# A change to a kernel

A Trainium2 kernel in raw Bass. Each change is traced through the code before it is run; then its result is given, and at the end why.

## The inputs

The reference program's inputs, by name, type and shape:

~~~text
r_dense_t: float32 [512, 256]
ids: int32 [512, 26]
tbl_0: float32 [125000, 64]
tbl_1: float32 [125000, 64]
tbl_2: float32 [12500, 64]
tbl_3: float32 [12500, 64]
tbl_4: float32 [125000, 64]
tbl_5: float32 [12500, 64]
tbl_6: float32 [12500, 64]
tbl_7: float32 [1000, 64]
tbl_8: float32 [12500, 64]
tbl_9: float32 [1250, 64]
tbl_10: float32 [12500, 64]
tbl_11: float32 [1000, 64]
tbl_12: float32 [12500, 64]
tbl_13: float32 [1000, 64]
tbl_14: float32 [1250, 64]
tbl_15: float32 [1250, 64]
tbl_16: float32 [1250, 64]
tbl_17: float32 [12500, 64]
tbl_18: float32 [1250, 64]
tbl_19: float32 [1000, 64]
tbl_20: float32 [1250, 64]
tbl_21: float32 [1000, 64]
tbl_22: float32 [1000, 64]
tbl_23: float32 [1250, 64]
tbl_24: float32 [1000, 64]
tbl_25: float32 [1250, 64]
W_top1: float32 [768, 512]
b_top1: float32 [512]
W_top2: float32 [512, 256]
b_top2: float32 [256]
W_top3: float32 [256, 1]
L0_rec_Wd: float32 [128, 256]
L0_rec_gd: float32 [128]
L0_rec_bd: float32 [128]
L0_rec_Ws: float32 [128, 64]
L0_rec_gs: float32 [128]
L0_rec_bs: float32 [128]
L0_rec_Wsi: float32 [32, 26]
L0_rec_gsi: float32 [32]
L0_rec_bsi: float32 [32]
L0_rec_Wl: float32 [512, 528]
L0_rec_gl: float32 [512]
L0_rec_bl: float32 [512]
~~~

## The kernel

This version passes the check below. Parts that the changes do not touch are left out, as marked.

~~~python
from contextlib import ExitStack
import concourse.bass as bass
import numpy as np
from concourse import mybir
F32 = mybir.dt.float32
F32R = mybir.dt.float32r
U32 = mybir.dt.uint32
ALU = mybir.AluOpType
ACT = mybir.ActivationFunctionType
AX = mybir.AxisListType
P = 128
B, N_TBL, D, E, PROJ = 512, 26, 64, 128, 32
VOCAB = [125000, 125000, 12500, 12500, 125000, 12500, 12500, 1000, 12500, 1250, 12500, 1000, 12500,
         1000, 1250, 1250, 1250, 12500, 1250, 1000, 1250, 1000, 1000, 1250, 1000, 1250]
MAXD, USED, D_DENSE = 512, 384, 256
H1, H2 = 512, 256
EPS = 1e-5
CHUNK = 64
NC = B // CHUNK
TILES = CHUNK * N_TBL // P
WIN = 16
NW = CHUNK // WIN
NG = WIN // 4
BLK = 128
NK = B // BLK
TOUCH = 6
C = PROJ + 2
WRAP = PROJ // 2
ROW = PROJ + WRAP
FEAT5 = ROW + PROJ
ONE = PROJ + 1
NQ = 4
QT = PROJ // NQ
PAIRS = [[0, 1], [2, 3], [4], [5, 6]]
NPAIR = 7
NBUF = 4
GROUP = [(0, 8), (8, TILES)]
SHIFT_ROWS = slice(D, D + 3)
def first_sample(t):
    return P * t // N_TBL
def pieces(w):
    out = []
    for t in range(TILES):
        lo, hi = first_sample(t), (P * t + P - 1) // N_TBL + 1
        a, b = max(lo, WIN * w), min(hi, WIN * (w + 1))
        if a < b:
            out.append((t, a - WIN * w, b - a, a - lo))
    return out
def tower(nc, tables, ids, base, consts, wst, wsi_rows, gs, bs, gsi_pairs, gsi, bsi, wlt, wlx,
          dense_t, wdt, gd, bd, gl, bl, w1, b1, w2, b2, w3, out):
    ctx = ExitStack()
    with ctx:
        def sb(name, shape, dt=F32):
            return ctx.enter_context(nc.sbuf_tensor(name, shape, dt))
        def sem(name):
            return ctx.enter_context(nc.semaphore(name))
# ... lines 57 to 59 left out
        NCONST = P + TILES * TOUCH + 2 * NQ * FEAT5 + 4
        const_sb = sb("const_sb", [P, NCONST])
        ident = const_sb[:, 0:P]
# ... lines 63 to 91 left out
        wlc = sb("wlc", [P, NQ, MAXD])
# ... lines 93 to 95 left out
        mm = sb("mm", [P, NQ, FEAT5])
        mmx = sb("mmx", [PROJ, FEAT5])
        mt = sb("mt", [P, NQ, FEAT5])
        wl5 = sb("wl5", [FEAT5, MAXD])
        dn = sb("dn", [P, 2, B])
        wd_sb = sb("wd_sb", [P, 2, E])
        wdc = sb("wdc", [P, 2, E])
        vec = sb("vec", [P, 2 + 3 + 3 + 4 + 2 + 2])
        gd_c, bd_c = vec[:, 0:1], vec[:, 1:2]
        gl_c, bl_c = vec[:, 2:5], vec[:, 5:8]
        b1_c, b2_c, w3_c = vec[:, 8:12], vec[:, 12:14], vec[:, 14:16]
        w1_sb = sb("w1_sb", [P, 5, H1])
        w2_sb = sb("w2_sb", [P, 4, H2])
# ... lines 109 to 113 left out
        xsq = sb("xsq", [P, B])
# ... lines 115 to 131 left out
        sd = sb("sd", [P, 2, WIN])
        r2 = sb("r2", [P, 2, WIN])
        T = sb("T", [P, 2, CHUNK, C])
        zs = sb("zs", [P, BLK // 4, C])
        ZT = sb("ZT", [P, ROW * (C + 1)])
        zt = ZT[:, 0:ROW * C].rearrange("p (c q) -> p c q", c=C)
        zp = sb("zp", [P, PROJ, WRAP])
        zf = sb("zf", [P, NQ + 1, BLK])
# ... lines 140 to 142 left out
        zn = sb("zn", [P, 3, BLK])
        h1d = sb("h1d", [P, 4, B])
        h1s = sb("h1s", [P, 4, BLK])
        h1 = sb("h1", [P, 4, BLK])
        h2 = sb("h2", [P, 2, BLK])
        y_sb = sb("y_sb", [1, B])
        ps = ctx.enter_context(nc.psum_tensor("ps", [P, 8, 512], F32))
# ... lines 150 to 152 left out
        vp = [ps[:, 4, :], ps[:, 5, :]]
        gp = ps[:, 6, :]
        fp = ps[:, 7, :]
        hd_bank = [up[0], up[1], gp, fp]
        GPW = NG * C
        ld_ids, ld_const, ld_ws, ld_wsi, ld_x, ld_dense, ld_vec, ld_wl, ld_top = [
            sem(n) for n in ("ld_ids", "ld_const", "ld_ws", "ld_wsi", "ld_x", "ld_dense", "ld_vec", "ld_wl", "ld_top")]
        gath = [[sem(f"gath{a}_{i}") for i in range(NPAIR)] for a in range(NBUF)]
        prep = sem("prep")
        idx_ok, wc_ok, mix_ok, wd_ok, fill_ok, m_ok = [
            sem(n) for n in ("idx_ok", "wc_ok", "mix_ok", "wd_ok", "fill_ok", "m_ok")]
        p_wce, p_gram, p_sw, p_x, p_xv, p_s, p_w5 = [
            sem(n) for n in ("p_wce", "p_gram", "p_sw", "p_x", "p_xv", "p_s", "p_w5")]
        a_wce, a_gram, a_sw, a_xsq, a_xsd, a_s, a_w5 = [
            sem(n) for n in ("a_wce", "a_gram", "a_sw", "a_xsq", "a_xsd", "a_s", "a_w5")]
        xt_ok, cf_ok, wlc_ok, wl_ok, es_hi_ok, es2_ok, u2_ok = [
            sem(n) for n in ("xt_ok", "cf_ok", "wlc_ok", "wl_ok", "es_hi_ok", "es2_ok", "u2_ok")]
        et_t, et_c, q_done, qe_done, var_ok, std_ok, rstd_ok, es_ok = [
            sem(n) for n in ("et_t", "et_c", "q_done", "qe_done", "var_ok", "std_ok", "rstd_ok", "es_ok")]
        u_done, u_copied, v_done, sq_ok, ss_ok, sd_ok, r2_ok, t_ok = [
            sem(n) for n in ("u_done", "u_copied", "v_done", "sq_ok", "ss_ok", "sd_ok", "r2_ok", "t_ok")]
        x_in, g_done, g_copied, zt_ok, zw_ok, f_t, f_c, f5_t, f5_ok = [
            sem(n) for n in ("x_in", "g_done", "g_copied", "zt_ok", "zw_ok", "f_t", "f_c", "f5_t", "f5_ok")]
        o_done, o_ss, o_sd, o_r, on_ok, z_t, z_c = [
            sem(n) for n in ("o_done", "o_ss", "o_sd", "o_r", "on_ok", "z_t", "z_c")]
        hd_done, hd_ok, m1_done, hs_ok, h1_ok, m2_done, h2_ok, m3_done, y_ok, out_ok = [
            sem(n) for n in ("hd_done", "hd_ok", "m1_done", "hs_ok", "h1_ok", "m2_done", "h2_ok", "m3_done", "y_ok", "out_ok")]
        LC = 5
        LV, LG = LC + 1, LC + 3
        SLOTS = NC * NW + LG + 11
        WL_SLOTS = [4, 5, 6, 8, 10]
        W5_SLOT = 12
        N = NC * NW
        def block_at(n, d):
            k, r = divmod(n - d - (2 * NW + LG), 2 * NW)
            return k if r == 0 and 0 <= k < NK else None
        block = ctx.enter_context(nc.Block())
        @block.sync
        def _(sp):
            sp.dma_start(ids_sb[:, :], ids).then_inc(ld_ids, 16)
            sp.dma_start(base_sb[:, :], base).then_inc(ld_ids, 16)
# ... lines 194 to 219 left out
        def _(pool):
            pool.wait_ge(idx_ok, 1)
            for c in range(NC):
                if c >= NBUF:
                    pool.wait_ge(es_ok, 2 * (c - NBUF + 1))
                for t in range(TILES):
                    at = c * TILES + t
                    nc.gpsimd.indirect_dma_start(
                        emb[:, c % NBUF, t, :], None, tables,
                        bass.IndirectOffsetOnAxis(ap=idx[:, at:at + 1], axis=0),
                    ).then_inc(gath[c % NBUF][t // 2], 16)
        @block.vector
        def _(dve):
            step = [0]
            def link(ins):
                step[0] += 1
                ins.then_inc(prep, 1)
                dve.wait_ge(prep, step[0])
            def centre(dst, src, total, shape, n):
                link(nc.vector.tensor_reduce(total, src, AX.X, ALU.add))
                link(nc.vector.scalar_tensor_tensor(
                    out=dst, in0=total.unsqueeze(len(shape) - 1).broadcast_to(shape), scalar=-1.0 / n,
                    in1=src, op0=ALU.mult, op1=ALU.add))
# ... lines 243 to 274 left out
            def three_rows(dst, parts, hi, a):
                link(nc.vector.tensor_copy(hi[SHIFT_ROWS, :], parts[SHIFT_ROWS, 0, :]))
                link(nc.vector.tensor_tensor(parts[SHIFT_ROWS, 1, :], parts[SHIFT_ROWS, 0, :],
                                             hi[SHIFT_ROWS, :].bitcast(F32), ALU.subtract))
                link(nc.vector.tensor_scalar(parts[SHIFT_ROWS, 2, :], parts[SHIFT_ROWS, 1, :], pick[:, a + 1:a + 2],
                                             None, ALU.mult))
                link(nc.vector.scalar_tensor_tensor(
                    out=dst, in0=hi[SHIFT_ROWS, :].bitcast(F32), scalar=pick[:, a:a + 1],
                    in1=parts[SHIFT_ROWS, 2, :], op0=ALU.mult, op1=ALU.add))
# ... lines 284 to 289 left out
            def finish_x():
                dve.wait_ge(ld_vec, 32)
                dve.wait_ge(a_xsd, 1)
                link(nc.vector.reciprocal(xr[:, :], xsd[:, :]))
                link(nc.vector.tensor_tensor(xn[:, :], vp[0], xr[:, :], ALU.mult))
                nc.vector.tensor_scalar(xt[:, :], xn[:, :], gd_c, bd_c, ALU.mult, ALU.add).then_inc(xt_ok, 1)
            def pair_coefficients():
                dve.wait_ge(ld_wl, 80)
                gq, gpr, bq, bp = (pp_sb[:, i, :] for i in range(4))
                nc.vector.tensor_tensor(cf[:, 0, :], gq, gpr, ALU.mult).then_inc(cf_ok, 1)
                link(nc.vector.tensor_tensor(cf[:, 1, :], gq, bp, ALU.mult))
                link(nc.vector.tensor_tensor(cf[:, 2, :], gpr, bq, ALU.mult))
                link(nc.vector.scalar_tensor_tensor(out=cf[:, 3, :], in0=bq, scalar=float(E), in1=bp,
                                                    op0=ALU.mult, op1=ALU.mult))
                link(nc.vector.tensor_tensor(
                    mt[:, :, :], hot_q, cf[:, 1, :].unsqueeze(2).broadcast_to([P, NQ, FEAT5]), ALU.mult))
                link(nc.vector.tensor_tensor(
                    mm[:, :, :], hot_p, cf[:, 2, :].unsqueeze(2).broadcast_to([P, NQ, FEAT5]), ALU.mult))
                link(nc.vector.tensor_tensor(mm[:, :, :], mm[:, :, :], mt[:, :, :], ALU.add))
                link(nc.vector.tensor_copy(mm[:, :, ONE], cf[:, 3, :]))
                link(nc.vector.tensor_scalar(mmx[:, :], const_sb[0:PROJ, 0:FEAT5], gsi_sb[:, :], None, ALU.mult))
                nc.vector.tensor_copy(mmx[:, PROJ:PROJ + 1], bsi_sb[:, :]).then_inc(m_ok, 1)
            def row_statistics(c, a):
                t0, t1 = GROUP[a]
                g = 2 * c + a + 1
                dve.wait_ge(q_done, g)
                nc.vector.tensor_tensor(qe[:, 0:t1 - t0, :], qp[:, 0:t1 - t0, :], emb[:, c % NBUF, t0:t1, :],
                                        ALU.mult).then_inc(qe_done, 1)
                dve.wait_ge(qe_done, g)
                nc.vector.tensor_reduce(var[:, t0:t1], qe[:, 0:t1 - t0, :], AX.X, ALU.add).then_inc(var_ok, 1)
            def scale_rows(c, a):
                t0, t1 = GROUP[a]
                g = 2 * c + a + 1
                dve.wait_ge(std_ok, g)
                nc.vector.reciprocal(rstd[:, t0:t1], std[:, t0:t1]).then_inc(rstd_ok, 1)
                dve.wait_ge(rstd_ok, g)
                nc.vector.tensor_tensor(
                    es[:, c % 2, t0:t1, :], emb[:, c % NBUF, t0:t1, :],
                    rstd[:, t0:t1].unsqueeze(2).broadcast_to([P, t1 - t0, D]), ALU.mult).then_inc(es_ok, 1)
            def low_part(c, a):
                t0, t1 = GROUP[a]
                dve.wait_ge(es_hi_ok, 2 * c + a + 1)
                nc.vector.tensor_tensor(es2[:, c % 2, t0:t1, 1, :], es[:, c % 2, t0:t1, :],
                                        es2[:, c % 2, t0:t1, 0, :].bitcast(F32), ALU.subtract).then_inc(es2_ok, 1)
            for n in range(SLOTS):
# ... lines 335 to 340 left out
                if 0 <= m < N:
                    dve.wait_ge(sq_ok, m + 1)
                    nc.vector.tensor_reduce(ss[:, m % 2, :], vsq[:, m % 2, :].rearrange("p (s q) -> p s q", s=WIN),
                                            AX.X, ALU.add).then_inc(ss_ok, 1)
                for piece, late in ((low_part, 4), (scale_rows, 3), (row_statistics, 2)):
                    for a in range(2):
                        c, w = divmod(n - late - 2 * a, NW)
                        if w == 0 and 0 <= c < NC:
                            piece(c, a)
                if n == 2:
                    finish_x()
                if n == 3:
                    pair_coefficients()
                k = block_at(n, 0)
                if k is not None:
                    dve.wait_ge(g_copied, 2 * NW * (k + 1))
                    if k >= 1:
                        dve.wait_ge(f5_ok, k)
                    else:
                        dve.wait_ge(fill_ok, 7)
                        dve.wait_ge(a_s, 1)
                    nc.vector.transpose(zt[:, :, 0:PROJ], zs[:, :, :].rearrange("p g c -> p c g")).then_inc(zt_ok, 1)
                    nc.vector.tensor_copy(ZT[:, PROJ:PROJ + 1], sumx[:, k:k + 1]).then_inc(zt_ok, 1)
                k = block_at(n, 5)
                if k is not None:
                    dve.wait_ge(o_sd, k + 1)
                    nc.vector.reciprocal(ost[:, 2:3], ost[:, 1:2]).then_inc(o_r, 1)
                k = block_at(n, 6)
                if k is not None:
                    dve.wait_ge(z_t, k + 1)
                    if k == 0:
                        dve.wait_ge(ld_top, 16 * 6)
                    for i in range(3):
                        nc.vector.tensor_scalar(zn[:, i, :], fp[:, i * BLK:(i + 1) * BLK], gl_c[:, i:i + 1],
                                                bl_c[:, i:i + 1], ALU.mult, ALU.add).then_inc(z_c, 1)
                k = block_at(n, 8)
                if k is not None:
                    dve.wait_ge(m1_done, k + 1)
                    if k == 0:
                        dve.wait_ge(hd_ok, 4)
                    nc.vector.tensor_tensor(h1s[:, :, :], fp.rearrange("p (i b) -> p i b", i=4),
                                            h1d[:, :, k * BLK:(k + 1) * BLK], ALU.add).then_inc(hs_ok, 1)
                k = block_at(n, 10)
                if k is not None:
                    dve.wait_ge(m3_done, k + 1)
                    nc.vector.tensor_copy(y_sb[:, k * BLK:(k + 1) * BLK], fp[0:1, 0:BLK]).then_inc(y_ok, 1)
                m = n - LV - 1
                if 0 <= m < N:
                    dve.wait_ge(sd_ok, m + 1)
# ... lines 390 to 392 left out
                    nc.vector.tensor_tensor(
                        T[:, cm % 2, WIN * wm:WIN * (wm + 1), 2:C],
                        vp[m % 2].rearrange("p (s q) -> p s q", s=WIN),
                        r2[:, m % 2, :].unsqueeze(2).broadcast_to([P, WIN, PROJ]), ALU.mult).then_inc(t_ok, 1)
        @block.scalar
        def _(act):
# ... lines 399 to 407 left out
            centred = [0]
            def centre(dst, src, scratch, total):
                at = centred[0]
                nc.scalar.activation(scratch, src, ACT.Copy, accum_out=total[:, 0:1]).then_inc(wlc_ok, 1)
                act.wait_ge(wlc_ok, at + 1)
                nc.scalar.mul(total[:, 1:2], total[:, 0:1], -1.0 / MAXD).then_inc(wlc_ok, 1)
                act.wait_ge(wlc_ok, at + 2)
                nc.scalar.activation(dst, src, ACT.Identity, bias=total[:, 1:2]).then_inc(wlc_ok, 1)
                act.wait_ge(wlc_ok, at + 3)
                centred[0] += 3
            def std_of_rows(c, a):
                t0, t1 = GROUP[a]
                act.wait_ge(var_ok, 2 * c + a + 1)
                nc.scalar.activation(std[:, t0:t1], var[:, t0:t1], ACT.Sqrt, bias=eps[:, 0:1]).then_inc(std_ok, 1)
            def high_part(c, a):
                t0, t1 = GROUP[a]
                act.wait_ge(es_ok, 2 * c + a + 1)
                nc.scalar.activation(es2[:, c % 2, t0:t1, 0, :], es[:, c % 2, t0:t1, :], ACT.Copy).then_inc(es_hi_ok, 1)
            for n in range(SLOTS):
                c, w = divmod(n, NW)
                m = n - LG - 1
                if 0 <= m < N:
                    act.wait_ge(g_done, m + 1)
                    if m % (2 * NW) == 0 and m:
                        act.wait_ge(zt_ok, 2 * (m // (2 * NW)))
                    g0 = NG * (m % (2 * NW))
                    nc.scalar.activation(
                        zs[:, g0:g0 + NG, :],
                        gp[:, 0:GPW].rearrange("p (g c) -> p g c", g=NG),
                        ACT.Copy).then_inc(g_copied, 1)
                for piece, late in ((high_part, 4), (std_of_rows, 3)):
                    for a in range(2):
# ... lines 440 to 443 left out
                if k is not None:
                    act.wait_ge(hs_ok, k + 1)
                    nc.scalar.activation(h1[:, :, :], h1s[:, :, :], ACT.Relu).then_inc(h1_ok, 1)
                k = block_at(n, 10)
                if k is not None:
                    act.wait_ge(m2_done, k + 1)
                    for i in range(2):
                        nc.scalar.activation(h2[:, i, :], fp[:, i * BLK:(i + 1) * BLK], ACT.Relu,
                                             bias=b2_c[:, i:i + 1]).then_inc(h2_ok, 1)
                if c < NC:
                    act.wait_ge(et_t, n + 1)
                    k = block_at(n, 3)
                    if k is not None:
                        act.wait_ge(f5_t, k + 1)
                        nc.scalar.activation(zf[0:FEAT5, NQ, :], etp[0:FEAT5, 2, :], ACT.Copy).then_inc(f5_ok, 1)
                    p0, np_ = PAIRS[w][0], len(PAIRS[w])
                    nc.scalar.activation(et[:, p0:p0 + np_, :], etp[:, 0:np_, :], ACT.Copy).then_inc(et_c, 1)
                k = block_at(n, 3)
                if k is not None:
# ... lines 463 to 468 left out
                if k is not None:
                    act.wait_ge(o_done, k + 1)
                    nc.scalar.activation(osq[:, :], fp, ACT.Square, accum_out=ost[:, 0:1]).then_inc(o_ss, 1)
                    act.wait_ge(o_ss, k + 1)
                    nc.scalar.activation(ost[:, 1:2], ost[:, 0:1], ACT.Sqrt, bias=eps[:, 0:1],
                                         scale=1.0 / MAXD).then_inc(o_sd, 1)
                m = n - LV - 1
                if 0 <= m < N:
                    act.wait_ge(ss_ok, m + 1)
                    nc.scalar.activation(sd[:, m % 2, :], ss[:, m % 2, :], ACT.Sqrt, bias=eps[:, 0:1],
                                         scale=1.0 / PROJ).then_inc(sd_ok, 1)
                m = n - LC
                if 0 <= m < N:
                    act.wait_ge(u_done, m + 1)
                    nc.scalar.activation(u1[:, m % 2, :], up[m % 2], ACT.Copy).then_inc(u_copied, 1)
                if w == 0 and 0 < c <= NC:
                    if c == 1:
                        act.wait_ge(xt_ok, 1)
                    k, h = divmod(c - 1, 2)
                    nc.scalar.activation(
                        T[:, (c - 1) % 2, :, 0].rearrange("p (g j) -> p g j", j=4),
                        xt[:, k * BLK:(k + 1) * BLK].rearrange("p (j g) -> p g j", j=4)[:, 16 * h:16 * h + 16, :],
                        ACT.Copy).then_inc(x_in, 1)
                if n < 4:
                    act.wait_ge(hd_done, n + 1)
                    nc.scalar.activation(h1d[:, n, :], hd_bank[n], ACT.Identity, bias=b1_c[:, n:n + 1]).then_inc(hd_ok, 1)
                if n == 0:
                    act.wait_ge(p_x, 1)
                    nc.scalar.activation(xsq[:, :], vp[0], ACT.Square).then_inc(a_xsq, 1)
                if n == 1:
                    act.wait_ge(p_xv, 1)
                    act.wait_ge(fill_ok, 3)
                    nc.scalar.activation(xsd[:, :], vp[1], ACT.Sqrt, bias=eps[:, 0:1]).then_inc(a_xsd, 1)
                if n == 5:
                    act.wait_ge(p_s, 1)
                    nc.scalar.activation(sumx[:, :], fp[:, 0:NK], ACT.Copy).then_inc(a_s, 1)
                if n in WL_SLOTS[:NQ]:
                    i = WL_SLOTS.index(n)
                    if i == 0:
                        act.wait_ge(ld_wl, 80)
                        act.wait_ge(cf_ok, 1)
                    centre(wlc[:, i, :], wl_sb[:, i, :], wlm[:, i, :], lsum[:, 2 * i:2 * i + 2])
                    nc.scalar.activation(wlm[:, i, :], wlc[:, i, :], ACT.Copy, scale=cf[:, 0, i:i + 1]).then_inc(wl_ok, 1)
                if n == WL_SLOTS[NQ]:
                    centre(wlxc[:, :], wlx_sb[:, :], wl5[0:PROJ, :], lsum[0:PROJ, 8:10])
                if n == W5_SLOT:
                    act.wait_ge(p_w5, 1)
                    nc.scalar.activation(wl5[:, :], fp[0:FEAT5, :], ACT.Copy).then_inc(a_w5, 1)
                k = block_at(n, 1)
                if k is not None:
                    act.wait_ge(zt_ok, 2 * k + 1)
                    nc.scalar.activation(zt[:, 2:C, PROJ:ROW], zt[:, 2:C, 0:WRAP], ACT.Copy).then_inc(zw_ok, 1)
                    act.wait_ge(zw_ok, 2 * k + 1)
                    at = 2 * ROW + 1
                    nc.scalar.activation(
                        zp[:, :, :],
                        ZT[:, at:at + (ROW + 1) * PROJ].rearrange("p (q r) -> p q r", q=PROJ)[:, :, 0:WRAP],
                        ACT.Copy).then_inc(zw_ok, 1)
                k = block_at(n, 5)
                if k is not None:
                    act.wait_ge(o_r, k + 1)
                    nc.scalar.activation(on[:, :], fp[:, 0:USED], ACT.Copy, scale=ost[:, 2:3]).then_inc(on_ok, 1)
                m = n - LV
                if 0 <= m < N:
# ... lines 533 to 537 left out
        def _(pe):
            pe.wait_ge(ld_const, 16)
            pe.wait_ge(wc_ok, 1)
            nc.tensor.transpose(fp[:, 0:P], wc[:, :], ident).then_inc(p_wce, 1)
            pe.wait_ge(a_wce, 1)
            nc.tensor.matmul(fp[:, P:P + D], wce[:, :], wce[:, 0:D], start=True, stop=True).then_inc(p_gram, 1)
            pe.wait_ge(mix_ok, 1)
            pe.wait_ge(fill_ok, 3)
            nc.tensor.matmul(up[0][:, 0:PROJ], ones_1[0:N_TBL, :], wsic[0:N_TBL, 0, :],
                             start=True, stop=True).then_inc(p_sw, 1)
            pe.wait_ge(a_gram, 2)
            pe.wait_ge(a_sw, 1)
            for n in range(SLOTS):
                c, w = divmod(n, NW)
                k = block_at(n, 3)
                if k is not None:
                    pe.wait_ge(et_c, min(n, N))
                    nc.tensor.transpose(etp[0:FEAT5, 2, :], ZT[:, 0:FEAT5], ident).then_inc(f5_t, 1)
                if c < NC:
                    for p in PAIRS[w]:
                        t0 = min(2 * p, TILES - 2)
                        pe.wait_ge(gath[c % NBUF][p], (c // NBUF + 1) * (32 if 2 * p + 1 < TILES else 16))
                        if n and p == PAIRS[w][0]:
                            pe.wait_ge(et_c, n)
                        last = nc.tensor.transpose(etp[:, p - PAIRS[w][0], :],
                                                   emb[:, c % NBUF, t0:t0 + 2, :].rearrange("p t d -> p (t d)"),
                                                   ident)
                    last.then_inc(et_t, 1)
                k = block_at(n, 6)
                if k is not None:
                    pe.wait_ge(on_ok, k + 1)
                    for i in range(3):
                        last = nc.tensor.transpose(fp[:, i * BLK:(i + 1) * BLK], on[:, i * BLK:(i + 1) * BLK], ident)
                    last.then_inc(z_t, 1)
                k = block_at(n, 10)
                if k is not None:
                    pe.wait_ge(h2_ok, 2 * k + 2)
                    for kk in range(2):
                        last = nc.tensor.matmul(fp[0:1, 0:BLK], w3_c[:, kk:kk + 1], h2[:, kk, :],
                                                start=(kk == 0), stop=(kk == 1))
                    last.then_inc(m3_done, 1)
                if 1 <= n <= N:
                    cq, wq = divmod(n - 1, NW)
                    pe.wait_ge(et_c, n)
# ... lines 582 to 620 left out
                if 0 <= m < N:
# ... lines 622 to 628 left out
                    for g in range(NG):
                        for j in range(4):
                            s = WIN * wm + 4 * g + j
                            at = C * g
                            last = nc.tensor.matmul(gp[32 * j:32 * j + 32, at:at + C], T[:, cm % 2, s, 2:C],
                                                    T[:, cm % 2, s, :], start=True, stop=True)
                    last.then_inc(g_done, 1)
                if n < 4:
                    if n == 0:
                        pe.wait_ge(ld_x, 32)
                        pe.wait_ge(ld_dense, 32)
                    for i in range(2):
                        last = nc.tensor.matmul(hd_bank[n], w1_sb[:, 3 + i, n * P:(n + 1) * P], dn[:, i, :],
                                                start=(i == 0), stop=(i == 1))
                    last.then_inc(hd_done, 1)
                if n == 0:
                    pe.wait_ge(wd_ok, 1)
                    for i in range(2):
                        last = nc.tensor.matmul(vp[0], wdc[:, i, :], dn[:, i, :], start=(i == 0), stop=(i == 1))
                    last.then_inc(p_x, 1)
                if n == 1:
                    pe.wait_ge(a_xsq, 1)
                    nc.tensor.matmul(vp[1], ones_e[:, :], xsq[:, :], start=True, stop=True).then_inc(p_xv, 1)
                if n == 4:
                    pe.wait_ge(xt_ok, 1)
                    pe.wait_ge(hd_ok, 4)
                    for k in range(NK):
                        last = nc.tensor.matmul(fp[:, k:k + 1], xt[:, k * BLK:(k + 1) * BLK], ones_1[:, 0:1],
                                                start=True, stop=True)
                    last.then_inc(p_s, 1)
                if n == W5_SLOT:
                    pe.wait_ge(a_s, 1)
                    pe.wait_ge(m_ok, 1)
                    pe.wait_ge(wlc_ok, 3 * (NQ + 1))
                    for i in range(NQ):
                        nc.tensor.matmul(fp[0:FEAT5, :], mm[:, i, :], wlc[:, i, :], start=(i == 0), stop=False)
                    nc.tensor.matmul(fp[0:FEAT5, :], mmx[:, :], wlxc[:, :], start=False, stop=True).then_inc(p_w5, 1)
                k = block_at(n, 3)
                if k is not None:
                    pe.wait_ge(f_c, k + 1)
                    for i in range(2):
                        nc.tensor.matmul(fp, zf[:, i, :], wlm[:, i, :], start=(i == 0), stop=False)
                k = block_at(n, 4)
                if k is not None:
                    pe.wait_ge(f5_ok, k + 1)
                    for i in range(2, NQ):
                        nc.tensor.matmul(fp, zf[:, i, :], wlm[:, i, :], start=False, stop=False)
                    nc.tensor.matmul(fp, zf[0:FEAT5, NQ, :], wl5[:, :], start=False, stop=True).then_inc(o_done, 1)
                k = block_at(n, 7)
                if k is not None:
                    pe.wait_ge(z_c, 3 * k + 3)
                    for i in range(4):
                        for kk in range(3):
                            last = nc.tensor.matmul(fp[:, i * BLK:(i + 1) * BLK], w1_sb[:, kk, i * P:(i + 1) * P],
                                                    zn[:, kk, :], start=(kk == 0), stop=(kk == 2))
                    last.then_inc(m1_done, 1)
                k = block_at(n, 9)
                if k is not None:
                    pe.wait_ge(h1_ok, k + 1)
                    for i in range(2):
                        for kk in range(4):
                            last = nc.tensor.matmul(fp[:, i * BLK:(i + 1) * BLK], w2_sb[:, kk, i * P:(i + 1) * P],
                                                    h1[:, kk, :], start=(kk == 0), stop=(kk == 3))
                    last.then_inc(m2_done, 1)
                k = block_at(n, 2)
                if k is not None:
                    pe.wait_ge(zw_ok, 2 * k + 2)
                    if k == 0:
                        pe.wait_ge(a_w5, 1)
                        pe.wait_ge(wl_ok, NQ)
                    if k >= 1:
                        pe.wait_ge(y_ok, k)
                    for i in range(NQ):
                        src = zp[:, QT * i:QT * (i + 1), :].rearrange("p q r -> p (q r)")
                        last = nc.tensor.transpose(fp[:, i * BLK:(i + 1) * BLK], src, ident)
                    last.then_inc(f_t, 1)
def layouts(inputs):
    f = {k: np.asarray(v) for k, v in inputs.items()}
    a = {}
    a["tables"] = np.concatenate([f[f"tbl_{i}"] for i in range(N_TBL)], 0)
    s = np.arange(B)
    order = s // BLK * BLK + 32 * (s % 4) + s % BLK // 4
    a["ids"] = f["ids"][order].reshape(NC * TILES, P).T
    starts = np.concatenate([[0], np.cumsum(VOCAB)[:-1]]).astype(a["ids"].dtype)
    a["base"] = np.tile(starts, B).reshape(NC * TILES, P).T
    rows = np.arange(TILES * P).reshape(TILES, P)
    mask = (rows // N_TBL - (rows[:, :1] // N_TBL))[:, :, None] == np.arange(TOUCH)
    q, k = np.meshgrid(np.arange(PROJ), 1 + np.arange(WRAP), indexing="ij")
    p = (q + k) % PROJ
    used = ~((k == WRAP) & (q >= WRAP))
    q, p, used = (x.reshape(NQ, P) for x in (q, p, used))
    hot = lambda x: (ROW + x[:, :, None] == np.arange(FEAT5)).transpose(1, 0, 2).reshape(P, -1)
    pick = np.zeros((P, 4))
    pick[SHIFT_ROWS] = [[1, 0, 1, 0], [1, 0, 0, 1], [0, 1, 1, 0]]
    a["consts"] = np.concatenate(
        [np.eye(P), mask.transpose(1, 0, 2).reshape(P, -1), hot(q), hot(p), pick], 1).astype(np.float32)
    a["wst"] = np.concatenate([f["L0_rec_Ws"].T] * 2, 0)
    a["wsi_rows"] = f["L0_rec_Wsi"].T[rows % N_TBL].transpose(1, 0, 2)
    a["gs"], a["bs"] = f["L0_rec_gs"][None], f["L0_rec_bs"][None]
    gsi, bsi = f["L0_rec_gsi"], f["L0_rec_bsi"]
    a["gsi_pairs"] = np.stack([gsi[q], gsi[p], bsi[q], bsi[p]]).transpose(2, 0, 1)
    a["gsi"], a["bsi"] = gsi[:, None], bsi[:, None]
    wl = f["L0_rec_Wl"].T
    i, j = np.maximum(p, q) + 1, np.minimum(p, q) + 1
    a["wlt"] = np.where(used[:, :, None], wl[i * (i - 1) // 2 + j], np.float32(0)).transpose(1, 0, 2)
    i = np.arange(PROJ) + 1
    a["wlx"] = wl[i * (i - 1) // 2]
    tiles = lambda x: x.reshape(-1, P, x.shape[-1]).transpose(1, 0, 2)
    cols = lambda x: x.reshape(-1, P).T
    a["dense_t"] = tiles(f["r_dense_t"].T)
    a["wdt"] = tiles(f["L0_rec_Wd"].T)
    a["gd"], a["bd"] = cols(f["L0_rec_gd"]), cols(f["L0_rec_bd"])
    a["gl"], a["bl"] = cols(f["L0_rec_gl"][:USED]), cols(f["L0_rec_bl"][:USED])
    w1 = f["W_top1"]
    a["w1"] = tiles(np.concatenate([w1[:USED], w1[MAXD:]], 0))
    a["b1"] = cols(f["b_top1"])
    a["w2"] = tiles(f["W_top2"])
    a["b2"] = cols(f["b_top2"])
    a["w3"] = cols(f["W_top3"][:, 0])
    return {"in_" + n: np.ascontiguousarray(x) for n, x in a.items()}
def kernel(**inputs):
# ... lines 750 to 754 left out
    for name, x in arrays.items():
        ap = nc.dram_tensor(name, x.shape, mybir.dt.from_np(x.dtype), kind="ExternalInput").ap()
        args.append(ap.bitcast(U32) if x.dtype.kind == "i" else ap)
    out = nc.dram_tensor("out_0", (1, B), F32, kind="ExternalOutput").ap()
# ... lines 759 to 762 left out
~~~

## The check

Each version is built for the chip and then run in the instruction-level simulator with its race detector on. The run must end, and the outputs must be finite and agree with the reference within bounds. A version can fail by a data race, a semaphore race, a deadlock, NaN or inf, wrong values, a read of memory that it has not written, or a refusal by the build. The simulator fills memory that was never written with NaN and refuses most reads of bytes that still belong to an earlier tile.

## Change 1, to the kernel above

~~~diff
--- before.py
+++ after.py
@@ -33,7 +33,7 @@
 QT = PROJ // NQ
 PAIRS = [[0, 1], [2, 3], [4], [5, 6]]
 NPAIR = 7
-NBUF = 4
+NBUF = 3
 GROUP = [(0, 8), (8, TILES)]
 SHIFT_ROWS = slice(D, D + 3)
 def first_sample(t):
@@ -132,7 +132,7 @@
         sd = sb("sd", [P, 2, WIN])
         r2 = sb("r2", [P, 2, WIN])
         T = sb("T", [P, 2, CHUNK, C])
-        zs = sb("zs", [P, BLK // 4, C])
+        zs = sb("zs", [P, 2, BLK // 4, C])
         ZT = sb("ZT", [P, ROW * (C + 1)])
         zt = ZT[:, 0:ROW * C].rearrange("p (c q) -> p c q", c=C)
         zp = sb("zp", [P, PROJ, WRAP])
@@ -180,8 +180,8 @@
         LC = 5
         LV, LG = LC + 1, LC + 3
         SLOTS = NC * NW + LG + 11
-        WL_SLOTS = [4, 5, 6, 8, 10]
-        W5_SLOT = 12
+        WL_SLOTS = [1, 2, 3, 4, 5]
+        W5_SLOT = 7
         N = NC * NW
         def block_at(n, d):
             k, r = divmod(n - d - (2 * NW + LG), 2 * NW)
@@ -347,11 +347,11 @@
                         c, w = divmod(n - late - 2 * a, NW)
                         if w == 0 and 0 <= c < NC:
                             piece(c, a)
-                if n == 2:
+                if n == 1:
                     finish_x()
                 if n == 3:
                     pair_coefficients()
-                k = block_at(n, 0)
+                k = block_at(n, 1)
                 if k is not None:
                     dve.wait_ge(g_copied, 2 * NW * (k + 1))
                     if k >= 1:
@@ -359,20 +359,12 @@
                     else:
                         dve.wait_ge(fill_ok, 7)
                         dve.wait_ge(a_s, 1)
-                    nc.vector.transpose(zt[:, :, 0:PROJ], zs[:, :, :].rearrange("p g c -> p c g")).then_inc(zt_ok, 1)
+                    nc.vector.transpose(zt[:, :, 0:PROJ], zs[:, k % 2, :, :].rearrange("p g c -> p c g")).then_inc(zt_ok, 1)
                     nc.vector.tensor_copy(ZT[:, PROJ:PROJ + 1], sumx[:, k:k + 1]).then_inc(zt_ok, 1)
                 k = block_at(n, 5)
                 if k is not None:
                     dve.wait_ge(o_sd, k + 1)
                     nc.vector.reciprocal(ost[:, 2:3], ost[:, 1:2]).then_inc(o_r, 1)
-                k = block_at(n, 6)
-                if k is not None:
-                    dve.wait_ge(z_t, k + 1)
-                    if k == 0:
-                        dve.wait_ge(ld_top, 16 * 6)
-                    for i in range(3):
-                        nc.vector.tensor_scalar(zn[:, i, :], fp[:, i * BLK:(i + 1) * BLK], gl_c[:, i:i + 1],
-                                                bl_c[:, i:i + 1], ALU.mult, ALU.add).then_inc(z_c, 1)
                 k = block_at(n, 8)
                 if k is not None:
                     dve.wait_ge(m1_done, k + 1)
@@ -380,10 +372,6 @@
                         dve.wait_ge(hd_ok, 4)
                     nc.vector.tensor_tensor(h1s[:, :, :], fp.rearrange("p (i b) -> p i b", i=4),
                                             h1d[:, :, k * BLK:(k + 1) * BLK], ALU.add).then_inc(hs_ok, 1)
-                k = block_at(n, 10)
-                if k is not None:
-                    dve.wait_ge(m3_done, k + 1)
-                    nc.vector.tensor_copy(y_sb[:, k * BLK:(k + 1) * BLK], fp[0:1, 0:BLK]).then_inc(y_ok, 1)
                 m = n - LV - 1
                 if 0 <= m < N:
                     dve.wait_ge(sd_ok, m + 1)
@@ -415,6 +403,8 @@
                 nc.scalar.activation(dst, src, ACT.Identity, bias=total[:, 1:2]).then_inc(wlc_ok, 1)
                 act.wait_ge(wlc_ok, at + 3)
                 centred[0] += 3
+            act.wait_ge(p_x, 1)
+            nc.scalar.activation(xsq[:, :], vp[0], ACT.Square).then_inc(a_xsq, 1)
             def std_of_rows(c, a):
                 t0, t1 = GROUP[a]
                 act.wait_ge(var_ok, 2 * c + a + 1)
@@ -428,11 +418,12 @@
                 m = n - LG - 1
                 if 0 <= m < N:
                     act.wait_ge(g_done, m + 1)
-                    if m % (2 * NW) == 0 and m:
-                        act.wait_ge(zt_ok, 2 * (m // (2 * NW)))
+                    k = m // (2 * NW)
+                    if m % (2 * NW) == 0 and k >= 2:
+                        act.wait_ge(zt_ok, 2 * (k - 1))
                     g0 = NG * (m % (2 * NW))
                     nc.scalar.activation(
-                        zs[:, g0:g0 + NG, :],
+                        zs[:, k % 2, g0:g0 + NG, :],
                         gp[:, 0:GPW].rearrange("p (g c) -> p g c", g=NG),
                         ACT.Copy).then_inc(g_copied, 1)
                 for piece, late in ((high_part, 4), (std_of_rows, 3)):
@@ -444,12 +435,16 @@
                 if k is not None:
                     act.wait_ge(hs_ok, k + 1)
                     nc.scalar.activation(h1[:, :, :], h1s[:, :, :], ACT.Relu).then_inc(h1_ok, 1)
-                k = block_at(n, 10)
-                if k is not None:
-                    act.wait_ge(m2_done, k + 1)
-                    for i in range(2):
-                        nc.scalar.activation(h2[:, i, :], fp[:, i * BLK:(i + 1) * BLK], ACT.Relu,
-                                             bias=b2_c[:, i:i + 1]).then_inc(h2_ok, 1)
+                k = block_at(n, 2)
+                if k is not None:
+                    act.wait_ge(zt_ok, 2 * k + 1)
+                    nc.scalar.activation(zt[:, 2:C, PROJ:ROW], zt[:, 2:C, 0:WRAP], ACT.Copy).then_inc(zw_ok, 1)
+                    act.wait_ge(zw_ok, 2 * k + 1)
+                    at = 2 * ROW + 1
+                    nc.scalar.activation(
+                        zp[:, :, :],
+                        ZT[:, at:at + (ROW + 1) * PROJ].rearrange("p (q r) -> p q r", q=PROJ)[:, :, 0:WRAP],
+                        ACT.Copy).then_inc(zw_ok, 1)
                 if c < NC:
                     act.wait_ge(et_t, n + 1)
                     k = block_at(n, 3)
@@ -477,10 +472,28 @@
                     act.wait_ge(ss_ok, m + 1)
                     nc.scalar.activation(sd[:, m % 2, :], ss[:, m % 2, :], ACT.Sqrt, bias=eps[:, 0:1],
                                          scale=1.0 / PROJ).then_inc(sd_ok, 1)
+                k = block_at(n, 10)
+                if k is not None:
+                    act.wait_ge(m2_done, k + 1)
+                    for i in range(2):
+                        nc.scalar.activation(h2[:, i, :], fp[:, i * BLK:(i + 1) * BLK], ACT.Relu,
+                                             bias=b2_c[:, i:i + 1]).then_inc(h2_ok, 1)
                 m = n - LC
                 if 0 <= m < N:
                     act.wait_ge(u_done, m + 1)
                     nc.scalar.activation(u1[:, m % 2, :], up[m % 2], ACT.Copy).then_inc(u_copied, 1)
+                k = block_at(n, 10)
+                if k is not None:
+                    act.wait_ge(m3_done, k + 1)
+                    nc.scalar.activation(y_sb[:, k * BLK:(k + 1) * BLK], fp[0:1, 0:BLK], ACT.Copy).then_inc(y_ok, 1)
+                k = block_at(n, 6)
+                if k is not None:
+                    if k == 0:
+                        act.wait_ge(ld_top, 16 * 6)
+                    act.wait_ge(z_t, k + 1)
+                    for i in range(3):
+                        nc.scalar.activation(zn[:, i, :], fp[:, i * BLK:(i + 1) * BLK], ACT.Identity,
+                                             bias=bl_c[:, i:i + 1], scale=gl_c[:, i:i + 1]).then_inc(z_c, 1)
                 if w == 0 and 0 < c <= NC:
                     if c == 1:
                         act.wait_ge(xt_ok, 1)
@@ -489,41 +502,31 @@
                         T[:, (c - 1) % 2, :, 0].rearrange("p (g j) -> p g j", j=4),
                         xt[:, k * BLK:(k + 1) * BLK].rearrange("p (j g) -> p g j", j=4)[:, 16 * h:16 * h + 16, :],
                         ACT.Copy).then_inc(x_in, 1)
-                if n < 4:
-                    act.wait_ge(hd_done, n + 1)
-                    nc.scalar.activation(h1d[:, n, :], hd_bank[n], ACT.Identity, bias=b1_c[:, n:n + 1]).then_inc(hd_ok, 1)
+                if 1 <= n < 5:
+                    i = n - 1
+                    act.wait_ge(hd_done, n)
+                    nc.scalar.activation(h1d[:, i, :], hd_bank[i], ACT.Identity, bias=b1_c[:, i:i + 1]).then_inc(hd_ok, 1)
                 if n == 0:
-                    act.wait_ge(p_x, 1)
-                    nc.scalar.activation(xsq[:, :], vp[0], ACT.Square).then_inc(a_xsq, 1)
-                if n == 1:
                     act.wait_ge(p_xv, 1)
                     act.wait_ge(fill_ok, 3)
                     nc.scalar.activation(xsd[:, :], vp[1], ACT.Sqrt, bias=eps[:, 0:1]).then_inc(a_xsd, 1)
-                if n == 5:
+                if n == 6:
                     act.wait_ge(p_s, 1)
                     nc.scalar.activation(sumx[:, :], fp[:, 0:NK], ACT.Copy).then_inc(a_s, 1)
                 if n in WL_SLOTS[:NQ]:
                     i = WL_SLOTS.index(n)
                     if i == 0:
                         act.wait_ge(ld_wl, 80)
-                        act.wait_ge(cf_ok, 1)
                     centre(wlc[:, i, :], wl_sb[:, i, :], wlm[:, i, :], lsum[:, 2 * i:2 * i + 2])
+                if 6 <= n < 6 + NQ:
+                    i = n - 6
+                    act.wait_ge(cf_ok, 1)
                     nc.scalar.activation(wlm[:, i, :], wlc[:, i, :], ACT.Copy, scale=cf[:, 0, i:i + 1]).then_inc(wl_ok, 1)
                 if n == WL_SLOTS[NQ]:
                     centre(wlxc[:, :], wlx_sb[:, :], wl5[0:PROJ, :], lsum[0:PROJ, 8:10])
-                if n == W5_SLOT:
+                if n == W5_SLOT + NQ:
                     act.wait_ge(p_w5, 1)
                     nc.scalar.activation(wl5[:, :], fp[0:FEAT5, :], ACT.Copy).then_inc(a_w5, 1)
-                k = block_at(n, 1)
-                if k is not None:
-                    act.wait_ge(zt_ok, 2 * k + 1)
-                    nc.scalar.activation(zt[:, 2:C, PROJ:ROW], zt[:, 2:C, 0:WRAP], ACT.Copy).then_inc(zw_ok, 1)
-                    act.wait_ge(zw_ok, 2 * k + 1)
-                    at = 2 * ROW + 1
-                    nc.scalar.activation(
-                        zp[:, :, :],
-                        ZT[:, at:at + (ROW + 1) * PROJ].rearrange("p (q r) -> p q r", q=PROJ)[:, :, 0:WRAP],
-                        ACT.Copy).then_inc(zw_ok, 1)
                 k = block_at(n, 5)
                 if k is not None:
                     act.wait_ge(o_r, k + 1)
@@ -547,6 +550,20 @@
                              start=True, stop=True).then_inc(p_sw, 1)
             pe.wait_ge(a_gram, 2)
             pe.wait_ge(a_sw, 1)
+            pe.wait_ge(wd_ok, 1)
+            for i in range(2):
+                last = nc.tensor.matmul(vp[0], wdc[:, i, :], dn[:, i, :], start=(i == 0), stop=(i == 1))
+            last.then_inc(p_x, 1)
+            def first_layer(i):
+                for kk in range(3):
+                    last = nc.tensor.matmul(fp[:, i * BLK:(i + 1) * BLK], w1_sb[:, kk, i * P:(i + 1) * P],
+                                            zn[:, kk, :], start=(kk == 0), stop=(kk == 2))
+                return last
+            def second_layer(i):
+                for kk in range(4):
+                    last = nc.tensor.matmul(fp[:, i * BLK:(i + 1) * BLK], w2_sb[:, kk, i * P:(i + 1) * P],
+                                            h1[:, kk, :], start=(kk == 0), stop=(kk == 3))
+                return last
             for n in range(SLOTS):
                 c, w = divmod(n, NW)
                 k = block_at(n, 3)
@@ -569,13 +586,29 @@
                     for i in range(3):
                         last = nc.tensor.transpose(fp[:, i * BLK:(i + 1) * BLK], on[:, i * BLK:(i + 1) * BLK], ident)
                     last.then_inc(z_t, 1)
+                k = block_at(n, 3)
+                if k is not None:
+                    pe.wait_ge(zw_ok, 2 * k + 2)
+                    if k == 0:
+                        pe.wait_ge(a_w5, 1)
+                        pe.wait_ge(wl_ok, NQ)
+                    if k >= 1:
+                        pe.wait_ge(y_ok, k)
+                    for i in range(NQ):
+                        src = zp[:, QT * i:QT * (i + 1), :].rearrange("p q r -> p (q r)")
+                        last = nc.tensor.transpose(fp[:, i * BLK:(i + 1) * BLK], src, ident)
+                    last.then_inc(f_t, 1)
                 k = block_at(n, 10)
                 if k is not None:
-                    pe.wait_ge(h2_ok, 2 * k + 2)
-                    for kk in range(2):
-                        last = nc.tensor.matmul(fp[0:1, 0:BLK], w3_c[:, kk:kk + 1], h2[:, kk, :],
-                                                start=(kk == 0), stop=(kk == 1))
-                    last.then_inc(m3_done, 1)
+                    second_layer(1).then_inc(m2_done, 1)
+                k = block_at(n, 5)
+                if k is not None:
+                    pe.wait_ge(f5_ok, k + 1)
+                    nc.tensor.matmul(fp, zf[0:FEAT5, NQ, :], wl5[:, :], start=False, stop=True).then_inc(o_done, 1)
+                k = block_at(n, 8)
+                if k is not None:
+                    first_layer(2)
+                    first_layer(3).then_inc(m1_done, 1)
                 if 1 <= n <= N:
                     cq, wq = divmod(n - 1, NW)
                     pe.wait_ge(et_c, n)
@@ -633,35 +666,32 @@
                             last = nc.tensor.matmul(gp[32 * j:32 * j + 32, at:at + C], T[:, cm % 2, s, 2:C],
                                                     T[:, cm % 2, s, :], start=True, stop=True)
                     last.then_inc(g_done, 1)
-                if n < 4:
-                    if n == 0:
+                if 1 <= n < 5:
+                    if n == 1:
                         pe.wait_ge(ld_x, 32)
                         pe.wait_ge(ld_dense, 32)
                     for i in range(2):
-                        last = nc.tensor.matmul(hd_bank[n], w1_sb[:, 3 + i, n * P:(n + 1) * P], dn[:, i, :],
+                        last = nc.tensor.matmul(hd_bank[n - 1], w1_sb[:, 3 + i, (n - 1) * P:n * P], dn[:, i, :],
                                                 start=(i == 0), stop=(i == 1))
                     last.then_inc(hd_done, 1)
                 if n == 0:
-                    pe.wait_ge(wd_ok, 1)
-                    for i in range(2):
-                        last = nc.tensor.matmul(vp[0], wdc[:, i, :], dn[:, i, :], start=(i == 0), stop=(i == 1))
-                    last.then_inc(p_x, 1)
-                if n == 1:
                     pe.wait_ge(a_xsq, 1)
                     nc.tensor.matmul(vp[1], ones_e[:, :], xsq[:, :], start=True, stop=True).then_inc(p_xv, 1)
-                if n == 4:
+                if n == 5:
                     pe.wait_ge(xt_ok, 1)
                     pe.wait_ge(hd_ok, 4)
                     for k in range(NK):
                         last = nc.tensor.matmul(fp[:, k:k + 1], xt[:, k * BLK:(k + 1) * BLK], ones_1[:, 0:1],
                                                 start=True, stop=True)
                     last.then_inc(p_s, 1)
-                if n == W5_SLOT:
-                    pe.wait_ge(a_s, 1)
-                    pe.wait_ge(m_ok, 1)
-                    pe.wait_ge(wlc_ok, 3 * (NQ + 1))
-                    for i in range(NQ):
-                        nc.tensor.matmul(fp[0:FEAT5, :], mm[:, i, :], wlc[:, i, :], start=(i == 0), stop=False)
+                if W5_SLOT <= n < W5_SLOT + NQ:
+                    i = n - W5_SLOT
+                    if i == 0:
+                        pe.wait_ge(a_s, 1)
+                        pe.wait_ge(m_ok, 1)
+                        pe.wait_ge(wlc_ok, 3 * (NQ + 1))
+                    nc.tensor.matmul(fp[0:FEAT5, :], mm[:, i, :], wlc[:, i, :], start=(i == 0), stop=False)
+                if n == W5_SLOT + NQ:
                     nc.tensor.matmul(fp[0:FEAT5, :], mmx[:, :], wlxc[:, :], start=False, stop=True).then_inc(p_w5, 1)
                 k = block_at(n, 3)
                 if k is not None:
@@ -670,38 +700,24 @@
                         nc.tensor.matmul(fp, zf[:, i, :], wlm[:, i, :], start=(i == 0), stop=False)
                 k = block_at(n, 4)
                 if k is not None:
-                    pe.wait_ge(f5_ok, k + 1)
                     for i in range(2, NQ):
                         nc.tensor.matmul(fp, zf[:, i, :], wlm[:, i, :], start=False, stop=False)
-                    nc.tensor.matmul(fp, zf[0:FEAT5, NQ, :], wl5[:, :], start=False, stop=True).then_inc(o_done, 1)
                 k = block_at(n, 7)
                 if k is not None:
                     pe.wait_ge(z_c, 3 * k + 3)
-                    for i in range(4):
-                        for kk in range(3):
-                            last = nc.tensor.matmul(fp[:, i * BLK:(i + 1) * BLK], w1_sb[:, kk, i * P:(i + 1) * P],
-                                                    zn[:, kk, :], start=(kk == 0), stop=(kk == 2))
-                    last.then_inc(m1_done, 1)
+                    first_layer(0)
+                    first_layer(1)
                 k = block_at(n, 9)
                 if k is not None:
                     pe.wait_ge(h1_ok, k + 1)
-                    for i in range(2):
-                        for kk in range(4):
-                            last = nc.tensor.matmul(fp[:, i * BLK:(i + 1) * BLK], w2_sb[:, kk, i * P:(i + 1) * P],
-                                                    h1[:, kk, :], start=(kk == 0), stop=(kk == 3))
-                    last.then_inc(m2_done, 1)
-                k = block_at(n, 2)
-                if k is not None:
-                    pe.wait_ge(zw_ok, 2 * k + 2)
-                    if k == 0:
-                        pe.wait_ge(a_w5, 1)
-                        pe.wait_ge(wl_ok, NQ)
-                    if k >= 1:
-                        pe.wait_ge(y_ok, k)
-                    for i in range(NQ):
-                        src = zp[:, QT * i:QT * (i + 1), :].rearrange("p q r -> p (q r)")
-                        last = nc.tensor.transpose(fp[:, i * BLK:(i + 1) * BLK], src, ident)
-                    last.then_inc(f_t, 1)
+                    second_layer(0)
+                k = block_at(n, 10)
+                if k is not None:
+                    pe.wait_ge(h2_ok, 2 * k + 2)
+                    for kk in range(2):
+                        last = nc.tensor.matmul(fp[0:1, 0:BLK], w3_c[:, kk:kk + 1], h2[:, kk, :],
+                                                start=(kk == 0), stop=(kk == 1))
+                    last.then_inc(m3_done, 1)
 def layouts(inputs):
     f = {k: np.asarray(v) for k, v in inputs.items()}
     a = {}
~~~

### Trace

**Step 1. Inventory.**
- NBUF 4→3: `emb`, `gath`, pool `es_ok` wait.
- `zs` gets two halves, chosen by k % 2.
- WL_SLOTS become 1–5. The W5 matmuls spread over slots 7–11 on `fp`.
- DVE: `finish_x` goes to slot 1. The block transpose and `sumx` copy go from d=0 to d=1. The zn and y writers leave DVE.
- ACT: xsq moves before the loop. The `zs` write has a new `zt_ok` wait. The zw block goes from d=1 to d=2, ahead of the et copy. h2, y and zn copies are placed mid-slot. hd runs in slots 1–4, p_xv in 0, a_s in 6, wlm scaling in 6–9, a_w5 in 11.
- PE: p_x moves before the loop. f_t moves from d=2 to d=3, after the `ZT[:, 0:FEAT5]` transpose. The layer matmuls and `o_done` are split over slots.

**Step 2. Constants.** NC=8, NW=4, N=32, LG=8, LV=6, SLOTS=51. `block_at(n,d)` gives n = 16+8k+d. Block 0 has base 16, block 2 base 32 and block 3 base 40. ROW=48 and FEAT5=80.

**Step 3. NBUF=3.** Chunk 3 waits for es_ok ≥ 2, both `scale_rows` of chunk 0, the second in DVE slot 5. PE needs chunk 3 in slot 12, so there is no cycle. es_ok follows std, var and q, which come after the transposes that read `emb`. The `gath` target (c//3+1)*32 is full before the next round is issued. Net SBUF change is +4352−3328 = 1024 bytes if `emb` is sized by NBUF (its line is left out). No total can be formed.

**Step 4. p_x before the loop: is dn loaded?** The PE waits ld_x/ld_dense are now in slot 1. Only `pe.wait_ge(wd_ok, 1)` precedes the matmul that reads `dn`. The DVE lines that give wd_ok and the DMA lines are left out. ld_x reaches 32, two transfers, fitting dense_t and wdt. A DVE wait for all 32 before wdc would cover dn too. The printed lines show no fault.

**Step 5. Prologue chain.** PE p_x → ACT `a_xsq` → PE slot 0 p_xv → ACT slot 0 xsd → DVE slot 1 `finish_x`. Each waits on an earlier item. vp[0] is read again by DVE in slot 1, and the first V product is near slot 6. No cycle shows.

**Step 6. fp in slots 4–11.** hd i=3 writes fp in slot 4 and ACT reads it. PE slot 5 waits `hd_ok` 4 before p_s. ACT slot 6 copies sumx. PE slot 7 waits `a_s`, `m_ok` and wlc_ok 15, which the five centres in slots 1–5 supply. The W5 matmuls accumulate 7, 8, 9, 10, 11 with start only at i=0, and no other fp matmul comes before slot 19. The group is intact. wlm as scratch is rewritten only after the centre's waits, and `cf_ok` comes from DVE slot 3.

**Step 7. zs halves.** For k=2 the ACT write waits zt_ok ≥ 2 (block 0 transposed); for k=3, ≥ 4 (block 1). Both match the half being reused. The DVE transpose waits g_copied 8(k+1), complete in ACT slot 16+8k. Closed.

**Step 8. Block fp chain.** f_t waits `y_ok` k, now from ACT at d=10 of block k−1, which is d=2 of block k. The o group runs d=3, 4, 5 and `o_done` comes with the last. zn is read by ACT after z_t, and first_layer waits z_c 3k+3. second_layer(1) needs no new wait, since it writes columns beside second_layer(0) after `h1_ok`. ACT waits m2_done, then PE waits h2_ok, then ACT waits m3_done, in an order both queues permit.

**Step 9. Who orders ZT before the f5 transpose?** PE at d=3 does `pe.wait_ge(et_c, min(n, N))` and then `nc.tensor.transpose(etp[0:FEAT5, 2, :], ZT[:, 0:FEAT5], ident)`. It reads ZT columns 0–79. DVE writes these by the transpose (zt_ok 2k+1) and column 32 by `tensor_copy(ZT[:, PROJ:PROJ + 1], sumx...)` (zt_ok 2k+2). f_t's zw_ok wait now comes after this read in the slot.

Block 0: the read is in slot 19 and et_c ≥ 19 needs ACT slot 18's et copy. That follows the zw block, which waited zt_ok 1. For column 32, PE slot 18's g matmul has m=10. It needs T m=10, written in DVE slot 17 after the sumx copy. Its wait lines are left out, but that data dependence must be served. Block 2 (slots 33–35) is the same with T m=26. Both closed.

**Step 10. Block 3.** DVE transpose and sumx copy are in slot 41, the PE read in slot 43. et_c's target is min(43, 32) = 32, met in ACT slot 31, so it orders nothing. g matmuls ended in slot 39 and T writes in slot 38.

The transpose part: PE slot 42 waits `h2_ok` 6 for block 2's d=10. In ACT slot 42 the h2 activations follow the zw block, which waited zt_ok 7. So the big transpose is ordered before PE slot 43.

The sumx copy: its only increment is zt_ok 8. The printed `zt_ok` waits are 2k+1 = 7 in ACT's zw block and at most 4 for zs. Is any later DVE increment waited on? In DVE slot 41 and 42 the T and ss branches are out of range (m = 34, 35), and the row pieces have ended. The block-2 hs add is in DVE slot 40, ahead of the copy. Block 2's y copy, formerly DVE d=10 (slot 42), is now on ACT. The next DVE block increment is o_r in slot 45, after the PE read.

**Step 11. The old order, as a cross-check.** Before the change the sumx copy was in DVE slot 40. The hs add of block 2 came later in that same slot, so hs_ok 3 → h1_ok 3 → PE slot 41 covered it. Moving the copy one slot later puts it behind the hs add, and this indirect edge is gone.

**Step 12. Could a left-out line restore it?** The gaps in the DVE loop and in PE's U/V part sit among branches bounded by N, already over by slot 38. The left-out ACT lines at d=3 are beside the f_c copies, and a wait there would reach PE only after its slot 43 read. In program order that read precedes the f_c wait. Nothing printed restores the edge. The Trainium skill's big-picture page says engines run in parallel and meet only through semaphores, so likely timing gives no order.

**Step 13. Weighing.** Values would probably be right in time, as ACT's two zw copies and block 2's head lie between. The detector, however, should meet DVE's write of ZT column 32 and PE's read of columns 0–79 unordered, in the last block. No deadlock or bad accumulation was found ahead of it. The forecast is a data race on ZT; the remaining doubt is in the left-out lines.

Verdict before the run: it fails with a data race (chance of passing: 14 in 100).

### Result

The version failed with a data race.

~~~text
RaceCondition: Single-core race (core 0)
READ(ZT) without proper synchronization with prior op WRITE(ZT) which is DVE instruction #267, but this READ is only synchronized with DVE instructions through #266.
Prior Instruction I-932 : DVE TensorCopy out=[dt.float32@ZT_set+32:[[1680, 128], [1, 1]]] in=[dt.float32@sumx_set+3:[[4, 128], [1, 1]]]  update:S[zt_ok]++1
Current Instruction I-3037 :  PE Matmult wait:S[et_c]>=32 out=[dt.float32@ps_set+256:[[4096, 80], [1, 128]]] in=[dt.float32@const_sb_set:[[850, 128], [1, 128]], dt.float32@ZT_set:[[1680, 128], [1, 80]]] start_tensor_calc=True stop_tensor_calc=True is_transpose=True tile_size=(128, 128) tile_position=(0, 0)  update:S[f5_t]++1
~~~

## Trying a fix

Step 10 found it: the unsynchronised write I-932, DVE #267, is block 3's sumx copy into ZT column 32 (increment zt_ok 8). The reader I-3037, PE's f5 transpose, waits only et_c 32 and is ordered through DVE #266.

~~~diff
--- before.py
+++ after.py
@@ -570,4 +570,5 @@
                 if k is not None:
                     pe.wait_ge(et_c, min(n, N))
+                    pe.wait_ge(zt_ok, 2 * k + 2)
                     nc.tensor.transpose(etp[0:FEAT5, 2, :], ZT[:, 0:FEAT5], ident).then_inc(f5_t, 1)
                 if c < NC:
~~~

Each block raises zt_ok twice, so 2k+2 counts block k's sumx copy; block 3 needs 8, given in DVE slot 41, before PE slot 43. That copy depends on g_copied 32 and f5_ok 3, both earlier than the read, so no cycle appears. Later increments follow on the same engine. No space is added. The remaining tail of block 3 keeps printed waits for fp, zp and zf; left-out lines are the doubt. Chance of passing: 88 in 100.

The patched version passed the check.

The run confirms that `zt_ok` 2k+2 closes the block 3 pair and that no deadlock or hidden second fault follows; the patched version was not run on a chip. It cures the fault. The count is needed in block 3 only, since blocks 0 to 2 are ordered already, and it gives up no part of the change. ACT's zw block could instead wait for 2k+2, reaching PE through `h2_ok`, but less directly.

## Why change 1 failed

The deciding rule is that a wait orders its engine only behind the increments that it counts and whatever is ordered before them, and the Trainium skill's big-picture page has engines synchronise only through semaphores. Besides step 11's route, the old kernel had a second cover: DVE's y copy in slot 42, behind the sumx copy, with PE's `y_ok` 3 wait; the change gives the y copy to ACT and puts that wait behind the read. A chip has a real hazard: PE could read an old column 32, though likely timing favours the copy (not run).

The trace in hindsight. The forecast was right, for the reported cause, and step 10 decided it. Three steps hold false details, none of which touches the cause. Step 3 gives one `gath` target for all pairs; pair 6 has a single tile and waits for (c//3+1)*16. Step 8 says that zn is read by ACT after `z_t`; ACT reads `fp` there and writes `zn`, which PE's `first_layer` reads. Step 9 calls block 2 the same as block 0, but in slot 35 `min(n, N)` is already 32, met in ACT slot 31, ahead of block 2's zw block in slot 34. There PE's `h2_ok` 4 wait in slot 34, behind that zw block, covers the transpose as in block 3, and the T m=26 route, through PE's g matmul in slot 34, covers the copy. Step 9 also has DVE write all of columns 0–79 in each block; its two writes leave out columns 33–47. Step 11 is incomplete: it names only the `hs_ok` route and leaves out the y copy. Steps 4, 9 and 12 leaned on left-out lines. The result settles step 12's doubt, since nothing unseen ordered the pair. The patched version passes with the early `dn` read of step 4 as it was, so that doubt closes for the simulator.

To carry over. When a producer or a wait moves by a slot in a software pipeline, check the last block separately: the steady-state waits have run out there, and a read must be ordered behind the last write of the bytes that it reads, by a count that includes it, here `zt_ok` 2k+2 and not 2k+1, or through the increment of a later compute instruction or drain of the producer's engine.
